# A change to a kernel

A Trainium2 kernel in raw Bass. Each change is traced through the code before it is run; then its result is given, and at the end why.

## The inputs

From the reference program:

~~~python
kernel_name = 'mk_prb_d1_jaxref_r4_0c5936'
_drawn_inputs = setup_inputs
def setup_inputs(seed: int=0):
    np.random.seed(seed)
    _w = jnp.asarray
    def _L0_attn_setup():
        import jax, jax.numpy as jnp
        import numpy as np
        HIDDEN = 512
        KEY = 512
        EPS = 1e-05
        key = jax.random.key(seed)
        k1, k2, k3 = jax.random.split(key, 3)
        B, S = (4, 512)
        x = jax.random.normal(k1, (B, S, HIDDEN), dtype=jnp.float32)
        bq = 1.0 / np.sqrt(HIDDEN)
        qkv = jax.random.uniform(k2, (HIDDEN, KEY * 3), minval=-bq, maxval=bq, dtype=jnp.float32)
        bo = 1.0 / np.sqrt(KEY)
        o_proj = jax.random.uniform(k3, (KEY, HIDDEN), minval=-bo, maxval=bo, dtype=jnp.float32)
        gamma = jnp.ones((HIDDEN,), dtype=jnp.float32)
        beta = jnp.zeros((HIDDEN,), dtype=jnp.float32)
        return {'x': x, 'qkv': qkv, 'o_proj': o_proj, 'gamma': gamma, 'beta': beta}
    _L0_attn_in = _L0_attn_setup()
    def _L0_ffn_setup():
        import jax, jax.numpy as jnp
        import numpy as np
        def _sparsify_2to4(h):
            B, S, I = h.shape
            g = h.reshape(B, S, I // 4, 4)
            a = jnp.abs(g)
            _, idx = jax.lax.top_k(a, 2)
            pos = jnp.arange(4)
            mask = (pos == idx[..., 0:1]) | (pos == idx[..., 1:2])
            return (g * mask.astype(g.dtype)).reshape(B, S, I)
        key = jax.random.key(seed)
        k1, k2, k3, k4 = jax.random.split(key, 4)
        B, S, H, I = (4, 512, 512, 2048)
        x = jax.random.normal(k1, (B, S, H), dtype=jnp.float32)
        w_gate = jax.random.normal(k2, (H, I), dtype=jnp.float32) / np.sqrt(H)
        w_up = jax.random.normal(k3, (H, I), dtype=jnp.float32) / np.sqrt(H)
        w_down = jax.random.normal(k4, (I, H), dtype=jnp.float32) / np.sqrt(I)
        return {'x': x, 'w_gate': w_gate, 'w_up': w_up, 'w_down': w_down}
    _L0_ffn_in = _L0_ffn_setup()
    _d = {'L0_attn_x': _L0_attn_in['x'], 'L0_attn_qkv': _L0_attn_in['qkv'], 'L0_attn_o_proj': _L0_attn_in['o_proj'], 'L0_attn_gamma': _L0_attn_in['gamma'], 'L0_attn_beta': _L0_attn_in['beta'], 'L0_ffn_w_gate': _L0_ffn_in['w_gate'], 'L0_ffn_w_up': _L0_ffn_in['w_up'], 'L0_ffn_w_down': _L0_ffn_in['w_down']}
    _x0 = _d['L0_attn_x']
    _d['L0_attn_x'] = jax.random.normal(jax.random.fold_in(jax.random.key(seed), 1), (1, 2048, 512), dtype=_x0.dtype)
    del _x0
    return _d
def setup_inputs(seed=0):
    import zlib
    import numpy as np
    out = dict(_drawn_inputs(seed))
    spreads = {'L0_attn_gamma': (1.0, 0.6), 'L0_attn_beta': (0.0, 0.526)}
    factors = {'L0_attn_qkv': 3.124, 'L0_attn_o_proj': 2.993}
    for name, (base, spread) in spreads.items():
        noise = np.random.default_rng([zlib.crc32(name.encode()), seed]).standard_normal(out[name].shape)
        drawn = base * np.exp(spread * noise) if base else spread * noise
        out[name] = jnp.asarray(drawn.astype(out[name].dtype))
    for name, factor in factors.items():
        out[name] = (out[name] * factor).astype(out[name].dtype)
    return out
~~~

## The kernel

This version passes the check below. Parts that the changes do not touch are left out, as marked.

~~~python
import concourse.bass as bass
from concourse import mybir
from contextlib import ExitStack
ALU = mybir.AluOpType
ACT = mybir.ActivationFunctionType
AX = mybir.AxisListType
F32 = mybir.dt.float32
F32R = mybir.dt.float32r
BF16 = mybir.dt.bfloat16
P = 128
W = 512
EPS = 1e-5
# ... lines 13 to 17 left out
def attention_ffn(nc, x, x_t, qkv_t, o_proj, gamma, beta, w_units, w_down, out):
    _, S, D = x.shape
    KT = D // P
    NT = S // P
    NCH = S // W
    TC = W // P
    G = 4
    NJ = w_down.shape[0] // (G * P)
    SCALE = float(D) ** -0.5
    assert D == W and KT == TC == NCH == G == NJ
# ... lines 28 to 34 left out
    row_stats_dram = nc.dram_tensor("row_stats", (NCH, 4, TC, P), F32, kind="Internal").ap()
    xn_dram = nc.dram_tensor("xn_t", (NCH, KT, P, W), F32, kind="Internal").ap()
# ... lines 37 to 39 left out
    N_Q = 2 * NQ
    ND = N_Q
# ... lines 42 to 46 left out
    xh_pre, xh, z, z_round, v = ([fills(kind, c) for c in range(NCH)] for kind in ("xh_pre", "xh", "z", "z_round", "v"))
    x_stats, x_rstd, x_scale, row_turn, row_copy, xw_load, row_store, row_spread, xt_load, xn_store = (
        [(kind, c, 0) for c in range(NCH)] for kind in ("x_stats", "x_rstd", "x_scale", "row_turn", "row_copy", "xw_load", "row_store",
                                                        "row_spread", "xt_load", "xn_store"))
    stat = [fills("stat", c) for c in range(NCH)]
    xn = [fills("xn", c)[0:2] for c in range(NCH)]
    exp = [("exp", n, 0) for n in range(NT)]
    hi, lo = ([fills(kind, m) for m in range(4)] for kind in ("split_hi", "split_lo"))
    steps = [step for k in range(3) for step in (hi[0][k], hi[1][k], lo[0][k], lo[1][k], qk_round[k])]
# ... lines 56 to 60 left out
    steps += [step for k in range(KT) for step in (*xh_pre[0][k + 1:k + 2], xh[0][k], z_round[0][k])]
    steps += [*vo, *stat[1][0:2], *z[0], *stat[1][2:4], x_stats[1], x_rstd[1], xw_load[3], v[0][0],
              ("scores", 0, 0), exp[0], x_scale[1], row_copy[1], v[0][1], row_turn[1], row_store[1], row_spread[1]]
    before = {3: [z_round[1][0]]}
# ... lines 65 to 86 left out
    def wide_units(c):
        whole = [*range(TC * c)]
        return whole[2 * TC:] + whole[:2 * TC] + [*range(TC * c, TC * (c + 1))]
    def wide_parts(c):
        own = TC * c
        return [(0,), (1,), *((u, u + 1) for u in range(2, own + TC, 2))]
# ... lines 93 to 95 left out
    def softmax(c, after, behind):
        last = len(wide_parts(c)) - 1
        order = [shift[c][0], exp_wide[c][0], *after.get(-1, []), shift[c][1], split[c][0], *after.get(0, []), shift[c][2], exp_wide[c][1]]
        for j in range(1, last + 1):
# ... lines 100 to 124 left out
    def score_spans(i):
        spans = [(keys[0], len(keys)) for keys in key_tiles(i)]
# ... lines 127 to 134 left out
    def unit_cols(c, u):
        return max(0, u - TC * c) * P
    def own_at(c, u):
        return sum(W - unit_cols(c, i) for i in range(TC * c, u))
# ... lines 139 to 148 left out
        elif kind in ("qk_weight", "vo_weight", "z", "v"):
            prod_no[kind, n, k] = len(prod_no)
            split_no[kind, n, k] = len(split_no)
    PROD_RING, TURN_RING, PT_RING = 4, 3, 2
    SUM_BANK = 1
    assert all(prod_no["v", c, 0] % PROD_RING == prod_no["z", c, 0] % PROD_RING == 0 for c in WIDE)
    with ExitStack() as ctx:
        def sem(name):
            return ctx.enter_context(nc.semaphore(name))
        KB = 1024
        base = (nc.sbuf_base + 31) // 32 * 32
        def at(name, offset, shape, dt):
            return nc.alloc_sbuf_tensor_at(name, shape, dt, offset=base + offset)
        bank = [ctx.enter_context(nc.psum_tensor(f"bank{b}", [P, W], F32)) for b in range(8)]
        prod_bank, turn_bank, o_bank = bank[0:4], bank[4:7], bank[7]
        def product_bank(no):
# ... lines 165 to 171 stand in the diff
        xh_raw = [at(f"xh_raw{c}", (32 + 8 * c) * KB, [P, KT, W], F32) for c in range(NCH)]
        v_hi = [at(f"v_hi{c}", (64 + 8 * c) * KB, [P, TC, D], F32R) for c in range(NCH)]
# ... lines 174 to 180 stand in the diff
        first_raw = at("first_raw", 144 * KB, [P, 2, G * W], F32)
# ... lines 182 to 188 stand in the diff
                                                              ("max_rows", (116, 22), [P, TC, P])))
        sum_pair, max_all = ({c: at(f"{name}{c}", o[c - 2] * KB, shape, F32) for c in WIDE}
                             for name, o, shape in (("sum_pair", (136, 168), [P, 2, W]), ("max_all", (140, 172), [P, W])))
        rows_late = at("rows_late", 156 * KB, [P, 2, W], F32)
        rows_wide = at("rows_wide", 88 * KB, [P, 2, TC, P], F32)
        spread = [at(f"spread{c}", o * KB, [P, 4, W], F32) for c, o in enumerate((48, 24, 56, 88))]
        warm = at("warm", 160 * KB, [P, W], BF16)
        X_hi = [at(f"X_hi{o}", 8 * o * KB, [P, 2, W], F32R) for o in range(NOP)]
        X_lo = [at(f"X_lo{o}", (8 * o + 4) * KB, [P, 2, W], F32R) for o in range(NOP)]
        b12_apart, b22_apart, t1_apart = (at(name, 8 * o * KB, [P, 2, W], F32) for name, o in (("b12_apart", B11), ("b22_apart", T2), ("t1_apart", T3)))
        X_raw = [at(f"X_raw{o}", (8 * o + 4) * KB, [P, 2, W], F32) for o in range(NOP)]
        beats_a, beats_b = at("beats_a", 160 * KB, [P, 2, W], BF16), at("beats_b", 162 * KB, [P, 2, W], BF16)
        beats_c, pair_sum = at("beats_c", 164 * KB, [P, 2, W], BF16), at("pair_sum", 166 * KB, [P, 2, W], BF16)
        wset = [at("wset0", 128 * KB, [P, 4, 2, NOP, P], F32R), at("wset1", 64 * KB, [P, 4, 2, NOP, P], F32R)]
        wsum = [at("wsum0", 128 * KB, [P, 4, 2, NOP, P], F32), at("wsum1", 64 * KB, [P, 4, 2, NOP, P], F32)]
        wsum_early = at("wsum_early", 160 * KB, [P, 4, NOP, P], F32)
# ... lines 205 to 211 left out
        hs_lo = [at(f"hs_lo{r}", o * KB, [P, W], F32R) for r, o in enumerate((156, 158, 92, 94))]
        mag_apart = at("mag_apart", 144 * KB, [P, G, W], F32)
        last_at = ((0, 8, 32), (64, 72, 80))
        last_mag = [at(f"last_mag{i}", o[0] * KB, [P, G, W], F32) for i, o in enumerate(last_at)]
        last_hi = [at(f"last_hi{i}", o[1] * KB, [P, G, W], F32R) for i, o in enumerate(last_at)]
        last_lo = [[at(f"last_lo{i}_{r}", (o[2] + 2 * r) * KB, [P, W], F32R) for r in range(G)] for i, o in enumerate(last_at)]
# ... lines 218 to 220 left out
        def small(name, cols, dt=F32):
            o = small_end[0]
            n = 1
            for c in cols:
                n *= c
            small_end[0] += (4 * n + 31) // 32 * 32
            return at(name, o, [P, *cols], dt)
        ident, causal, causal_t = small("ident", [P]), small("causal", [P]), small("causal_t", [P])
# ... lines 229 to 233 left out
        radicand = small("radicand", [NCH, 2, TC])
        rows_turned_t = small("rows_turned_t", [P])
        row_stat = small("row_stat", [NCH, 4, TC, 1])
        one_rstd, neg_mean_rstd = small("one_rstd", [NT]), small("neg_mean_rstd", [NT])
        part_max = small("part_max", [2, NCH + 1])
        row_max, neg_max = small("row_max", [2]), small("neg_max", [2])
        row_sum, inv_sum = small("row_sum", [NT]), small("inv_sum", [NT])
        turned = [(xT_hi[2], xT_lo[2]), (xT_hi[3], xT_lo[3]), (v_hi[1], v_lo[1]), (v_hi[0], v_lo[0])]
        affine_loaded = sem("affine_loaded")
        xw_loaded, xt_loaded = [sem("xw0_loaded"), sem("xw1_loaded")], [sem(f"xt_loaded{c}") for c in range(NCH)]
        row_stat_stored, spread_loaded, spread0_loaded = sem("row_stat_stored"), sem("spread_loaded"), sem("spread0_loaded")
        xn_stored = [sem(f"xn_stored{c}") for c in range(NCH)]
# ... lines 246 to 255 left out
        xn_scaled, xn_ready = sem("xn_scaled"), [sem(f"xn_ready{c}") for c in range(NCH)]
        turn_full, turn_hi, turn_free = sem("turn_full"), sem("turn_hi"), sem("turn_free")
        prod_full, prod_hi, prod_free = sem("prod_full"), sem("prod_hi"), sem("prod_free")
        vec_step = sem("vec_step")
# ... lines 260 to 266 left out
        wide_full, wide_kept, max_folded = sem("wide_full"), sem("wide_kept"), sem("max_folded")
# ... lines 268 to 282 left out
        block = ctx.enter_context(nc.Block())
# ... lines 284 to 322 left out
        def raw_unit(c, u, lo=False):
            own = TC * c
            if u < min(own, 2 * TC):
                return (wide_lo if lo else wide_raw)[:, u, :]
            if u < own:
                return (more_lo if lo else more_raw)[:, u - 2 * TC, :]
            a = own_at(c, u)
            return (own_lo if lo else own_raw)[:, a:a + W - unit_cols(c, u)]
        def raw_part(c, j, lo=False):
            units, own = wide_parts(c)[j], TC * c
            u, n = units[0], len(units)
            if u < min(own, 2 * TC):
                return (wide_lo if lo else wide_raw)[:, u:u + n, :].rearrange("p u w -> p (u w)")
            if u < own:
                return (more_lo if lo else more_raw)[:, u - 2 * TC:u - 2 * TC + n, :].rearrange("p u w -> p (u w)")
            a, b = own_at(c, u), own_at(c, u + n)
            return (own_lo if lo else own_raw)[:, a:b]
        def hi_part(c, j):
            width = sum(W - unit_cols(c, u) for u in wide_parts(c)[j])
# ... lines 342 to 352 left out
        @block.sync
        def _(sp):
# ... lines 355 to 398 left out
            for kind, n, k in steps:
# ... lines 400 to 402 left out
                elif kind == "xt_load":
                    if n == 1:
                        sp.wait_ge(prod_full, prod_no["qk_weight", 0, KT - 1] + 1)
                    elif n == 2:
                        sp.wait_ge(xn_ready[1], 2)
                    else:
                        sp.wait_ge(stats_ready, NCH)
# ... lines 410 to 434 left out
                elif kind == "rows_load" and n >= NT - 2:
                    sp.wait_ge(prod_full, prod_no["v", NCH - 1, KT - 1] + 1)
                    sp.dma_start(row_slot(n), x_tiles[n]).then_inc(rows_loaded[n % 2], 16)
                elif kind == "X_load":
                    sp.wait_ge(wide_full, N_UNITS)
# ... lines 440 to 446 left out
                elif kind == "w_load":
                    sp.wait_ge(prod_full, len(prod_no))
# ... lines 449 to 512 left out
        @block.gpsimd
        def _(pool):
            nc.gpsimd.memset(ident[:], 0.0).then_inc(pool_step, 1)
            nc.gpsimd.memset(causal[:], 0.0).then_inc(pool_step, 1)
# ... lines 517 to 521 left out
            nc.gpsimd.affine_select(out=causal[:], in_=causal[:], compare_op=ALU.is_ge, fill=MASKED, base=0,
# ... lines 523 to 525 left out
            done = 4
            for kind, n, k in steps:
                if kind == "x_rstd":
                    own = slice(n * TC, (n + 1) * TC)
                    pool.wait_ge(stats_ready, n + 1)
                    var = mean_var[:, own, 1]
                    nc.gpsimd.tensor_scalar(radicand[:, n, 0, :], var, EPS, None, ALU.add).then_inc(pool_step, 1)
                    nc.gpsimd.tensor_scalar(radicand[:, n, 1, :], var, 1.0 + EPS, EPS * EPS, ALU.mult, ALU.add).then_inc(pool_step, 1)
                    done += 2
                    pool.wait_ge(pool_step, done)
                    nc.gpsimd.tensor_tensor(row_stat[:, n, 0:4:2, :, 0], radicand[:, n, :, :], neg_half[:], ALU.pow).then_inc(rstd_ready, 1)
        @block.tensor
        def _(pe):
            def three(dst, pairs, **flags):
                for n, ((l_hi, l_lo), (r_hi, r_lo)) in enumerate(pairs):
                    pe.matmul(dst, l_hi, r_hi, start=(n == 0 and flags.get("first", True)), stop=False)
# ... lines 542 to 547 stand in the diff
            def cols(t, k, a, b):
                return t[0][:, k, a:b], t[1][:, k, a:b]
            def product(kind, n, k, lhs, a, rhs, amid=0, other=None):
                pairs, dst = [(cols(lhs, q, a, a + P), cols(rhs, q, 0, W)) for q in range(KT)], bank_of_product(prod_no[kind, n, k])[:]
                if amid:
                    three(dst, pairs[:amid], last=False)
                    other(n)
                three(dst, pairs[amid:], first=(amid == 0)).then_inc(prod_full, 1)
            def keys_of(t, count, q):
                c, b = divmod(t, TC)
                if b + count <= TC:
                    return xT_hi[c][:, q, b * P:(b + count) * P], xT_lo[c][:, q, b * P:(b + count) * P]
                assert (c, b, count) == (0, TC - 1, 2)
                a, far = (c * KT + q) * W + b * P, KT * W - b * P
                hi, lo = (wide[:, a:a + 2 * far].rearrange("p (b w) -> p b w", w=far)[:, :, 0:P] for wide in keys_all)
                return hi, lo
# ... lines 564 to 569 stand in the diff
                three(dst, [(cols((zg_hi, zg_lo), q, a, a + P), keys_of(t, count, q)) for q in range(KT)]).then_inc(prod_full, 1)
            def row_bank_free(no):
                if no < TURN_RING:
                    pe.wait_ge(prod_free, 2 * KT)
            def turn_rows(n):
                c = 0 if n == 1 else n
                no = turn_no["row_turn", n]
                if no >= TURN_RING:
                    pe.wait_ge(turn_free, no - TURN_RING + 1)
                row_bank_free(no)
                pe.wait_ge(scale_ready, n + 1)
                pe.transpose(turn_bank[no % TURN_RING][0:(n + 1 - c) * 4 * TC, 0:P], row_stat[:, c:n + 1, :, :, :].rearrange("p c v t o -> p (c v t o)"),
                             ident[:]).then_inc(turn_full, 1)
            def turn_probs(n, g):
                no = turn_no["probs", n, g]
                dst_bank = turn_bank[no % TURN_RING]
# ... lines 586 to 588 left out
                for b, t in enumerate(key_tiles(n)[g]):
                    last = pe.transpose(dst_bank[:, b * P:(b + 1) * P], raw[:, n % 2, t * P:(t + 1) * P], ident[:])
                last.then_inc(turn_full, 1)
            def turn_head(n):
                pe.wait_ge(exp_ready, n + 1)
                for g in range(len(key_tiles(n))):
                    turn_probs(n, g)
            def attend_group(n, g):
                keys, slot = key_tiles(n)[g], group_no[n, g] % PT_RING
                pe.wait_ge(turn_free, turn_no["probs", n, g] + 1)
                three(attended_bank(n)[:], [((pT_hi[:, slot, b * P:(b + 1) * P], pT_lo[:, slot, b * P:(b + 1) * P]),
                                   (v_hi[g][:, b, :], v_lo[g][:, b, :])) for b, t in enumerate(keys)],
                      first=(g == 0), last=(g == len(key_tiles(n)) - 1)).then_inc(group_attended, 1)
            def wide_scores(c, u):
                t, a, seen = wide_units(c)[u], unit_cols(c, u), units_ahead[c]
                if u < PROD_RING:
                    pe.wait_ge(prod_free, prod_no["z", c, KT - 1] + 1 if c == WIDE[0] else prod_no["v", c - 1, KT - 1] + 1)
                    if c > WIDE[0] and u == SUM_BANK:
                        pe.wait_ge(sums_read, c - WIDE[0])
# ... lines 608 to 613 stand in the diff
                    last = pe.transpose(dst[:, b * P:(b + 1) * P], src(b), ident[:])
                last.then_inc(signal, 1)
            def turn_max(c):
                pe.wait_ge(rows_ready, TC * c)
                pe.wait_ge(turn_free, len(turn_no))
                pe.wait_ge(max_folded, c - WIDE[0] + 1)
                turn_four(bank[4], lambda b: max_one[c][:, b * P:(b + 1) * P], max_turned)
            def spread_max(c):
                pe.wait_ge(max_rows_ready, c - WIDE[0] + 1)
                turn_four(bank[5], lambda b: max_rows[c][:, b, :], max_spread)
            def turn_sums(c):
                if c == WIDE[-1]:
                    pe.wait_ge(prod_free, len(prod_no))
                else:
                    pe.wait_ge(prod_free, prod_no["v", c, KT - 1] + 1)
                pe.wait_ge(sums_ready, c - WIDE[0] + 1)
                turn_four(prod_bank[SUM_BANK], lambda b: sum_pair[c][:, 0, b * P:(b + 1) * P], sums_turned)
            def meet_values(c, j):
                pe.wait_ge(wide_ready, parts_ahead[c] + j + 1)
                a = 0
                for u in wide_parts(c)[j]:
                    t, skip = wide_units(c)[u], unit_cols(c, u)
                    hi, lo = hi_part(c, j)[:, a:a + W - skip], raw_unit(c, u, True)
                    a += W - skip
                    for b in range(skip // P, TC):
                        x = b * P - skip
                        last = three(bank[4 + b][:], [((hi[:, x:x + P], lo[:, x:x + P]), (v_hi[t // TC][:, t % TC, :], v_lo[t // TC][:, t % TC, :]))],
                                     first=(u == 0), last=(u == TC * c + b))
                        if u == TC * c + b:
                            last = last.then_inc(tile_met, 1)
                if j < len(wide_parts(c)) - 1:
                    last.then_inc(met, 1)
            def part(of, n, m, q, lhs, left, rhs, right):
                no = prod_no[of, n, m]
                first = q == 0 and left == right == 0
                if first and products_ahead(no):
                    pe.wait_ge(prod_free, products_ahead(no))
                return pe.matmul(product_bank(no)[:], lhs[left][:, q, m * P:(m + 1) * P], rhs[right][:, q, :],
                                 start=first, stop=(q == KT - 1 and right == 1))
            def whole_parts(of, n, q, lhs, rhs):
                for m in range(KT):
                    part(of, n, m, q, lhs, 0, rhs, 0)
                    part(of, n, m, q, lhs, 1, rhs, 0)
                    part(of, n, m, q, lhs, 0, rhs, 1).then_inc(prod_full, 1)
            def weight_round(of, q, left, right):
# ... lines 659 to 677 left out
                for m in range(KT):
                    last = part(of, 0, m, q, lhs, 0, rhs, 1)
                    if q == KT - 1:
                        last.then_inc(prod_full, 1)
            def z_round(n, q):
                lhs, rhs = (mu_hi, mu_lo), (xT_hi[n], xT_lo[n])
                pe.wait_ge(prod_free, prod_no["qk_weight", 0, KT - 1] + 1)
# ... lines 685 to 691 left out
                for m in range(KT):
                    if n == WIDE[-1] and q == 0:
                        pe.wait_ge(wide_kept, units_ahead[n] - PROD_RING + 1 + m)
# ... lines 695 to 707 left out
            for kind, n, k in steps:
# ... lines 709 to 716 left out
                elif kind == "x_turn":
                    pe.wait_ge(prod_free, 2)
                    for i in range(2):
                        pe.wait_ge(rows_wide_ready, i + 1)
                        for t in range(TC):
                            last = pe.transpose(bank[i][:, t * P:(t + 1) * P], rows_wide[:, i, t, :], ident[:])
                        last.then_inc(rows_turned, 1)
                elif kind == "v":
                    pe.wait_ge(prod_free, prod_no["vo_weight", 0, KT - 1] + 1)
                    pe.wait_ge(xh_ready, KT * (n + 1))
                    if n == WIDE[-1]:
                        pe.wait_ge(wide_kept, N_UNITS - PROD_RING + 1 + k)
                        product(kind, n, k, (xT_hi[n], xT_lo[n]), k * P, (vo_hi, vo_lo), *((3, turn_max), (2, spread_max), (), ())[k])
                        continue
                    product(kind, n, k, (xT_hi[n], xT_lo[n]), k * P, (vo_hi, vo_lo))
                elif kind == "scores":
                    pe.wait_ge(prod_free, prod_no["z", n // TC, KT - 1] + 1)
# ... lines 734 to 737 left out
                elif kind == "attend":
                    if n >= 1:
                        pe.wait_ge(rows_ready, n)
                    else:
                        pe.wait_ge(prod_free, 2 * KT)
                    pe.wait_ge(prod_free, prod_no["v", n // TC, n % TC] + 1)
# ... lines 744 to 751 left out
                elif kind == "meet":
                    u = wide_parts(n)[k][-1]
                    if u >= TC * n:
                        pe.wait_ge(prod_free, prod_no["v", n, u - TC * n] + 1)
# ... lines 756 to 758 left out
            pe.wait_ge(prod_free, len(prod_no))
            pe.wait_ge(turn_free, len(turn_no))
            def block_product(m, n, w_op, x_op, dst, first):
                for kt in range(2):
# ... lines 763 to 766 left out
                    last = pe.matmul(dst[:], u[:, 1, :], x_hi, start=False, stop=(kt == 1), skip_group_check=True)
                last.then_inc(full[m], 1)
            def gate_up(n):
                X, Y, Z = bank[0:2], bank[2:4], bank[4:6]
# ... lines 771 to 815 left out
            def bank_free(i, t):
                no, last = TC * i + t, N_Q - 1
# ... lines 818 to 820 left out
                elif i == ND - 3:
                    if t == 2:
                        pe.wait_ge(silu_ready, 4 * last + 1)
                    else:
                        pe.wait_ge(hid_ready, 4 * last + 1)
                elif i == ND - 1:
                    if t == 0:
                        pe.wait_ge(silu_ready, 4 * last + 3)
                    elif t == 1:
                        pe.wait_ge(hid_ready, 4 * last + 3)
                    else:
                        pe.wait_ge(summed[t - 2], 2 * last + 2)
            def down_part(i, t, r):
# ... lines 834 to 838 left out
                last = pe.matmul(dst, s_lo, d_h, start=False, stop=(r == G - 1 and i != ND - 3))
                if r == G - 1:
                    last.then_inc(down_full, 1)
            def last_part(dst, r, a):
# ... lines 843 to 847 left out
                last = pe.matmul(dst, s_lo, d_h, start=False, stop=(r == G - 1))
                if r == G - 1:
                    last.then_inc(down_full, 1)
# ... lines 851 to 888 left out
        @block.scalar
        def _(act):
# ... lines 891 to 895 left out
            def probs_hi(n, g):
# ... lines 897 to 901 left out
                nc.scalar.copy(pT_hi[:, gno % PT_RING, 0:width], turn_bank[no % TURN_RING][:, 0:width]).then_inc(turn_hi, 1)
            def operands_hi(q, m):
# ... lines 904 to 906 left out
                nc.scalar.copy(wset[q % 2][:, m, 0, :, :], sums_at(q, m)).then_inc(w_hi, 1)
            def down_hi(j, some=range(2)):
                for h in some:
                    act.wait_ge(dw_loaded[h], 16 * (j + 1))
                    nc.scalar.copy(dw_at(j)[:, h, 0, :, :], dw_raw_at(j)[:, h, 1, :, :]).then_inc(dw_hi, 1)
            def X_halves(p, some):
                for o in some:
# ... lines 914 to 929 left out
                    nc.scalar.copy(X_hi[o][:], (t1_apart if p and o == T1 else X_raw[o])[:]).then_inc(X_hi_ready, 1)
            act.dma_start(w_raw(0, 0)[:, 0:P], qkv_tiles[0, 0][:, 0:P]).then_inc(left_quarter_loaded, 16)
            for kind, n, k in steps:
                if kind == "split_hi" and (n, k) in ((0, 0), (1, 1)):
                    pass
                elif kind == "split_hi" and (n, k) == (1, 0):
                    act.wait_ge(w_loaded[1][0], 16)
                    nc.scalar.copy(turned[1][0][:, 0, 0:W // 2], w_raw(1, 0)[:, 0:W // 2]).then_inc(w_hi_ready[1], 1)
                elif kind == "split_hi":
                    act.wait_ge(w_loaded[n][k], 16)
                    nc.scalar.copy(turned[n][0][:, k, :], w_raw(n, k)).then_inc(w_hi_ready[n], 1)
                elif kind == "xh":
# ... lines 942 to 948 left out
                    nc.scalar.activation(xT_hi[n][:, k, :], xh_raw[n][:, k, :], ACT.Identity, bias=beta_t[:, k:k + 1]).then_inc(xh_hi_ready, 1)
                elif kind == "x_turn":
                    act.wait_ge(rows_turned, 2)
                    for i in range(2):
                        nc.scalar.copy(spread[0][:, 2 + i, :], bank[i][:]).then_inc(rows_kept, 1)
                elif kind in ("qk_weight", "vo_weight", "z") or (kind == "v" and n < NCH - 1) or kind == "v_keep":
                    kind = "v" if kind == "v_keep" else kind
                    no = prod_no[kind, n, k]
                    dst = {"qk_weight": mu_hi, "vo_weight": vo_hi, "z": zg_hi, "v": v_hi[n]}[kind]
                    act.wait_ge(prod_full, no + 1)
                    if (kind, n, k) == ("v", 2, 0):
                        act.wait_ge(stats_ready, 3)
                    if (kind, n, k) == ("v", NCH - 1, 0):
                        act.wait_ge(xn_ready[n], 2)
                    nc.scalar.copy(dst[:, k, :], product_bank(no)[:]).then_inc(prod_hi, 1)
                elif kind == "w_hi":
                    operands_hi(n, k)
                elif kind == "rows_store" and n < OLD:
                    act.wait_ge(rows_ready, n + 1)
                    act.dma_start(resid_dram[n], rows[:, n % 2, :]).then_inc(resid_stored, 16)
                elif kind == "rows_load" and 2 <= n < OLD + 2:
                    act.wait_ge(resid_stored, 16 * (n - 1))
                    act.dma_start(rows[:, n % 2, :], x_tiles[n]).then_inc(rows_loaded[n % 2], 16)
                elif kind == "head":
                    for g in range(len(key_tiles(n))):
                        probs_hi(n, g)
                elif kind == "exp":
# ... lines 976 to 982 stand in the diff
                        act.wait_ge(prod_full, prod_no["z", NCH - 1, KT - 1] + 1)
                    nc.scalar.copy(max_all[n][:], bank[5][:]).then_inc(max_kept, 1)
                elif kind == "exp_wide":
                    act.wait_ge(shifted, parts_ahead[n] + k + 1)
                    nc.scalar.activation(raw_part(n, k), raw_part(n, k), ACT.Exp, scale=SCALE).then_inc(exp_made, 1)
                elif kind == "split":
                    act.wait_ge(exp_made, parts_ahead[n] + k + 1)
                    if k >= 3:
                        act.wait_ge(met, met_ahead[n] + k - 1)
                    nc.scalar.copy(hi_part(n, k), raw_part(n, k)).then_inc(wide_hi_ready, 1)
                elif kind == "X_hi":
                    X_halves(0, X_ORDER[n:n + 1])
            def snapshot(m, n, fill, src, dst, wait_hid, wait_hs):
                act.wait_ge(full[m], FILLS * n + fill)
                if wait_hid:
# ... lines 998 to 1000 left out
                nc.scalar.copy(dst[:], src[:]).then_inc(kept[m], 1)
            def magnitude(i, r):
                nc.scalar.activation(mag_at(i)[:, r, :], unit_of(down_half[i], r)[:], ACT.Abs).then_inc(mag_ready, 1)
            def kept_hi(i, some=range(G)):
                if i == ND - 3:
                    act.wait_ge(down_full, TC * i)
                for r in some:
                    act.wait_ge(picked, G * i + r + 1)
                    nc.scalar.copy(hs_hi_at(i)[:, r, :], unit_of(down_half[i], r)[:]).then_inc(hs_hi_ready, 1)
# ... lines 1010 to 1106 left out
        @block.vector
        def _(dve):
            made, inverse_made = [0], {}
            def step(ins):
                made[0] += 1
                ins.then_inc(vec_step, 1)
                return made[0]
# ... lines 1114 to 1119 left out
            def sums(q, some=(0, 1, 2, 3)):
# ... lines 1121 to 1124 left out
                nc.vector.tensor_tensor(s1, s3, a22, ALU.add).then_inc(w_step, 1)
# ... lines 1126 to 1139 left out
            def row_step(n):
                slot = row_slot(n)
                dve.wait_ge(rows_loaded[n % 2], 16 * (n // 2 + 1))
                rows_scaled = step(nc.vector.tensor_scalar(slot, slot, one_rstd[:, n:n + 1], neg_mean_rstd[:, n:n + 1], ALU.mult, ALU.add))
                dve.wait_ge(vec_step, inverse_made[n])
                dve.wait_ge(vec_step, rows_scaled)
# ... lines 1146 to 1149 left out
                nc.vector.scalar_tensor_tensor(out=slot, in0=attended_bank(n)[:], scalar=inv_sum[:, n:n + 1], in1=slot,
                                               op0=ALU.mult, op1=ALU.add).then_inc(rows_ready, 1)
            def X_sum(dst, a, b):
                nc.vector.tensor_tensor(dst[:], a[:], b[:], ALU.subtract).then_inc(X_summed, 1)
            def X_lo_half(p, i):
                o = X_order(p)[i]
                dve.wait_ge(X_hi_ready, NOP * p + i + 1)
                src = t1_apart if p and o == T1 else X_raw[o]
                nc.vector.tensor_tensor(X_lo[o][:], src[:], X_hi[o][:].bitcast(F32), ALU.subtract).then_inc(X_ready, 1)
# ... lines 1159 to 1172 left out
                dve.wait_ge(full[1], FILLS * (NQ - 1) + F_P4)
                X_sum(X_raw[T4], X_raw[B21], X_raw[T2])
            wide_done, sums_done = {}, {}
            def largest(c, u):
                own, seen, half = TC * c, units_ahead[c], max_pair[c]
                if u < own:
                    if u % 2 == 0 or u == 1:
                        return
                    pair = raw_part(c, u // 2 + 1)
                    dve.wait_ge(wide_kept, seen + u + 1)
                    if u == 3:
                        first_two = wide_raw[:, 0:2, :].rearrange("p u w -> p (u w)")
                        wide_done[c] = step(nc.vector.tensor_tensor(two_halves(half), first_two, pair, ALU.max))
                    else:
                        dve.wait_ge(vec_step, wide_done[c])
                        wide_done[c] = step(nc.vector.tensor_tensor(two_halves(half), two_halves(half), pair, ALU.max))
# ... lines 1189 to 1194 stand in the diff
            def shift_part(c, j):
                if j == 0:
                    dve.wait_ge(max_kept, c - WIDE[0] + 1)
                units = wide_parts(c)[j]
                if units[0] < TC * c:
                    n = len(units)
                    block = raw_part(c, j).rearrange("p (u w) -> p u w", w=W)
                    nc.vector.tensor_tensor(block, block, max_all[c][:].rearrange("p (o w) -> p o w", o=1).broadcast_to((P, n, W)),
                                            ALU.subtract).then_inc(shifted, 1)
                    return
                for u in units:
                    last = nc.vector.tensor_tensor(raw_unit(c, u), raw_unit(c, u), max_all[c][:, unit_cols(c, u):W], ALU.subtract)
                last.then_inc(shifted, 1)
            def add_part(c, j):
                sums, units = sum_pair[c], wide_parts(c)[j]
                dve.wait_ge(exp_made, parts_ahead[c] + j + 1)
                if j < 2:
                    sums_done[c] = step(nc.vector.tensor_copy(sums[:, j, :], raw_part(c, j)))
                    return
                dve.wait_ge(vec_step, sums_done[c])
                if units[0] < TC * c:
                    sums_done[c] = step(nc.vector.tensor_tensor(two_halves(sums), two_halves(sums), raw_part(c, j), ALU.add))
                    return
                for u in units:
                    half = sums[:, u % 2, unit_cols(c, u):W]
                    sums_done[c] = step(nc.vector.tensor_tensor(half, half, raw_unit(c, u), ALU.add))
# ... lines 1221 to 1228 left out
            for kind, n, k in steps:
# ... lines 1230 to 1244 left out
                elif kind == "stat":
# ... lines 1246 to 1249 left out
                    stats_made = step(nc.vector.bn_stats(stats[:, k, :], xw[n % 2][:, k, :]))
                elif kind == "x_stats":
                    dve.wait_ge(vec_step, stats_made)
                    for t in range(TC):
                        last = nc.vector.bn_aggr(mean_var[:, n * TC + t, :], stats[:, t, :])
                    last.then_inc(stats_ready, 1)
                elif kind == "x_scale":
                    dve.wait_ge(rstd_ready, n + 1)
                    own = slice(n * TC, (n + 1) * TC)
                    mean, rstd = mean_var[:, own, 0], row_stat[:, n, 0, :, 0]
                    nc.vector.scalar_tensor_tensor(out=row_stat[:, n, 1, :, 0], in0=mean, scalar=-1.0, in1=rstd, op0=ALU.mult, op1=ALU.mult)
                    nc.vector.tensor_scalar(one_rstd[:, own], rstd, 1.0, None, ALU.add)
                    nc.vector.scalar_tensor_tensor(out=neg_mean_rstd[:, own], in0=mean, scalar=-1.0, in1=rstd, op0=ALU.mult, op1=ALU.mult)
# ... lines 1263 to 1269 left out
                elif kind == "xh_pre":
# ... lines 1271 to 1278 left out
                    part, src, gain = xh_raw[n][:, k, :], xt_raw[n][k // 2][:, k % 2, :], gamma_t[:, k:k + 1]
                    scale_row, shift_row = spread[n][:, 2, :], spread[n][:, 3, :]
                    done = step(nc.vector.scalar_tensor_tensor(out=part, in0=src, scalar=gain, in1=scale_row, op0=ALU.mult, op1=ALU.mult))
                    dve.wait_ge(vec_step, done)
                    nc.vector.scalar_tensor_tensor(out=part, in0=shift_row, scalar=gain, in1=part, op0=ALU.mult,
                                                   op1=ALU.add).then_inc(xh_scaled, 1)
                elif kind == "xn":
# ... lines 1286 to 1288 left out
                    done = step(nc.vector.tensor_tensor(t[:], t[:], row_over(n, 0), ALU.mult))
                    dve.wait_ge(vec_step, done)
                    nc.vector.tensor_tensor(t[:], t[:], row_over(n, 1), ALU.add).then_inc(xn_ready[n], 1)
# ... lines 1292 to 1302 left out
                elif kind == "xh":
                    dve.wait_ge(xh_hi_ready, KT * n + k + 1)
                    nc.vector.scalar_tensor_tensor(out=xT_lo[n][:, k, :], in0=xh_raw[n][:, k, :], scalar=beta_t[:, k:k + 1],
                                                   in1=xT_hi[n][:, k, :].bitcast(F32), op0=ALU.add, op1=ALU.subtract).then_inc(xh_ready, 1)
                elif kind in ("qk_weight", "vo_weight", "z") or (kind == "v" and n < NCH - 1) or kind == "v_keep":
                    kind = "v" if kind == "v_keep" else kind
                    no = prod_no[kind, n, k]
                    dst_hi, dst_lo = {"qk_weight": (mu_hi, mu_lo), "vo_weight": (vo_hi, vo_lo), "z": (zg_hi, zg_lo),
# ... lines 1311 to 1313 left out
                        dve.wait_ge(xn_stored[0 if n == 2 else n], 32)
                    nc.vector.tensor_tensor(dst_lo[:, k, :], product_bank(no)[:], dst_hi[:, k, :].bitcast(F32),
                                            ALU.subtract).then_inc(prod_free, 1)
                elif kind == "scores":
                    spans, slot, parts = score_spans(n), n % 2, 0
                    if n >= 2:
                        dve.wait_ge(exp_ready, n - 1)
                    for g, (first, count) in enumerate(spans):
                        no = prod_no[kind, n, g]
                        src = prod_bank[no % PROD_RING]
                        dve.wait_ge(prod_full, no + 1)
                        full_w = count * P - (P if g == len(spans) - 1 else 0)
                        if full_w:
                            last = nc.vector.tensor_scalar(raw[:, slot, first * P:first * P + full_w], src[:, 0:full_w], 1.0, None, ALU.mult,
                                                           ALU.max, accum_out=part_max[:, slot, parts:parts + 1])
                            parts += 1
# ... lines 1330 to 1336 stand in the diff
                    done = step(nc.vector.reduce_max(row_max[:, slot:slot + 1], part_max[:, slot, 0:parts + 1], AX.X))
                    dve.wait_ge(vec_step, done)
                    nc.vector.tensor_scalar(neg_max[:, slot:slot + 1], row_max[:, slot:slot + 1], -SCALE, None,
                                            ALU.mult).then_inc(max_ready, 1)
                elif kind == "head":
                    for g in range(len(key_tiles(n))):
                        probs_lo(n, g)
                    inverse_made[n] = step(nc.vector.reciprocal(inv_sum[:, n:n + 1], row_sum[:, n:n + 1]))
                elif kind == "block_sum":
                    b11, b12, b22, b21 = blocks_of(0)
                    for c in (0, 1):
                        dve.wait_ge(xn_stored[c], 32)
                    nc.vector.tensor_tensor(b11[:], b12[:], b11[:], ALU.subtract).then_inc(block_summed, 1)
                    dve.wait_ge(block_summed, 1)
                    nc.vector.tensor_tensor(b12[:], b22[:], b12[:], ALU.subtract).then_inc(block_summed, 1)
                    dve.wait_ge(block_summed, 2)
# ... lines 1353 to 1357 left out
                elif kind == "max_fold":
                    dve.wait_ge(vec_step, wide_done[n])
                    nc.vector.tensor_tensor(max_one[n][:], max_pair[n][:, 0, :], max_pair[n][:, 1, :], ALU.max).then_inc(max_folded, 1)
                elif kind == "max_turn":
                    dve.wait_ge(max_turned, n - WIDE[0] + 1)
                    done = step(nc.vector.reduce_max(wide_max[:], bank[4][:].rearrange("p (b k) -> p b k", k=P), AX.X))
                    dve.wait_ge(vec_step, done)
# ... lines 1365 to 1368 left out
                elif kind == "split":
                    add_part(n, k)
                    dve.wait_ge(wide_hi_ready, parts_ahead[n] + k + 1)
                    dve.wait_ge(vec_step, sums_done[n])
                    nc.vector.tensor_tensor(raw_part(n, k, True), raw_part(n, k), hi_part(n, k).bitcast(F32), ALU.subtract).then_inc(wide_ready, 1)
                    if k == len(wide_parts(n)) - 1:
                        nc.vector.tensor_tensor(sum_pair[n][:, 0, :], sum_pair[n][:, 0, :], sum_pair[n][:, 1, :], ALU.add).then_inc(sums_ready, 1)
                elif kind == "sum_turn":
                    dve.wait_ge(sums_turned, n - WIDE[0] + 1)
                    own = slice(n * TC, (n + 1) * TC)
                    nc.vector.reduce_sum(row_sum[:, own], prod_bank[SUM_BANK][:].rearrange("p (b k) -> p b k", k=P), AX.X).then_inc(sums_read, 1)
                    dve.wait_ge(sums_read, n - WIDE[0] + 1)
                    done = step(nc.vector.reciprocal(inv_sum[:, own], row_sum[:, own]))
                    for t in range(n * TC, (n + 1) * TC):
                        inverse_made[t] = done
# ... lines 1384 to 1387 left out
            def add_sum(m, n, src, fill, dst, snaps):
                dve.wait_ge(full[m], FILLS * n + fill)
                dve.wait_ge(kept[m], 3 * n + snaps)
                nc.vector.tensor_tensor(dst[:], src[:], dst[:], ALU.add).then_inc(summed[m], 1)
# ... lines 1392 to 1402 left out
            def add_down(i, t):
# ... lines 1404 to 1408 left out
                nc.vector.tensor_tensor(acc[:, tile, :], down_bank(i, t)[:], acc[:, tile, :], ALU.add).then_inc(added, 1)
# ... lines 1410 to 1418 left out
            def count_beats(i):
                picks = i * PICK
                dve.wait_ge(pick_step, picks + 4)
                nc.vector.tensor_tensor(pair_sum[:], beats_b[:], beats_c[:], ALU.add).then_inc(pick_step, 1)
                dve.wait_ge(pick_step, picks + 5)
                nc.vector.tensor_tensor(beats_b[:, 0, :], beats_b[:, 0, :], beats_c[:, 1, :], ALU.add).then_inc(pick_step, 1)
                nc.vector.tensor_tensor(beats_b[:, 1, :], beats_b[:, 1, :], beats_c[:, 0, :], ALU.add).then_inc(pick_step, 1)
                dve.wait_ge(pick_step, picks + 7)
                nc.vector.tensor_tensor(pair_sum[:, 0, :], pair_sum[:, 0, :], beats_a[:, 0, :], ALU.add).then_inc(pick_step, 1)
                nc.vector.tensor_tensor(pair_sum[:, 1, :], pair_sum[:, 1, :], beats_a[:, 0, :], ALU.subtract).then_inc(pick_step, 1)
                nc.vector.tensor_tensor(beats_b[:, 0, :], beats_a[:, 1, :], beats_b[:, 0, :], ALU.subtract).then_inc(pick_step, 1)
                nc.vector.tensor_tensor(beats_b[:, 1, :], beats_b[:, 1, :], beats_a[:, 1, :], ALU.add).then_inc(pick_step, 1)
# ... lines 1431 to 1579 left out
            for k, a in enumerate((0, W // 2)):
                dve.wait_ge(down_full, TC * ND + k)
                nc.vector.tensor_tensor(acc[:, tile, a:a + W // 2], last_halves[k], acc[:, tile, a:a + W // 2], ALU.add).then_inc(added, 1)
# ... lines 1583 to 1614 left out
~~~

## The check

Each version is built for the chip and then run in the instruction-level simulator with its race detector on. The run must end, and the outputs must be finite and agree with the reference within bounds. A version can fail by a data race, a semaphore race, a deadlock, NaN or inf, wrong values, a read of memory that it has not written, or a refusal by the build. The simulator fills memory that was never written with NaN and refuses most reads of bytes that still belong to an earlier tile.

## Change 1, to the kernel above

~~~diff
--- before.py
+++ after.py
@@ -165,7 +165,8 @@
             return bank[no] if KT <= no < 2 * KT else prod_bank[no % PROD_RING]
         def products_ahead(no):
             return 0 if no < 2 * KT else no - 2 * KT + 1 if no < 3 * KT else no - PROD_RING + 1
-        keys_all = [at(name, o * KB, [P, NCH * KT * W], F32R) for name, o in (("xT_hi", 0), ("xT_lo", 32))]
+        keys_both = at("xT", 0, [P, 2, NCH * KT * W], F32R)
+        keys_all = [keys_both[:, h, :] for h in range(2)]
         xT_hi, xT_lo = ([wide[:, c * KT * W:(c + 1) * KT * W].rearrange("p (k w) -> p k w", w=W) for c in range(NCH)] for wide in keys_all)
         xt_raw = [[at(f"xt_raw{c}_{h}", o * KB, [P, 2, W], F32) for h, o in enumerate(pair)]
                   for c, pair in enumerate(((112, 116), (16, 20), (24, 28), (120, 124)))]
@@ -174,7 +175,8 @@
         v_lo = [at(f"v_lo{c}", (96 + 8 * c) * KB, [P, TC, D], F32R) for c in range(NCH)]
         mu_hi, mu_lo = at("mu_hi", 128 * KB, [P, KT, W], F32R), at("mu_lo", 136 * KB, [P, KT, W], F32R)
         vo_hi, vo_lo = at("vo_hi", 144 * KB, [P, KT, W], F32R), at("vo_lo", 152 * KB, [P, KT, W], F32R)
-        zg_hi, zg_lo = at("zg_hi", 160 * KB, [P, KT, W], F32R), at("zg_lo", 168 * KB, [P, KT, W], F32R)
+        zg_both = at("zg", 160 * KB, [P, 2, KT * W], F32R)
+        zg_hi, zg_lo = (zg_both[:, h, :].rearrange("p (k w) -> p k w", w=W) for h in range(2))
         raw = at("raw", 176 * KB, [P, 2, G * W], F32)
         rows = at("rows", 192 * KB, [P, 2, W], F32)
         pT_hi, pT_lo = at("pT_hi", 196 * KB, [P, PT_RING, W], F32R), at("pT_lo", 200 * KB, [P, PT_RING, W], F32R)
@@ -182,7 +184,8 @@
         xw = [at(f"xw{i}", o * KB, [P, TC, D], F32) for i, o in enumerate((80, 120))]
         wide_raw, wide_lo = at("wide_raw", 176 * KB, [P, 2 * TC, W], F32), at("wide_lo", 176 * KB, [P, 2 * TC, W], F32R)
         more_raw, more_lo = at("more_raw", 48 * KB, [P, TC, W], F32), at("more_lo", 48 * KB, [P, TC, W], F32R)
-        own_raw, own_lo = at("own_raw", 196 * KB, [P, 5 * W // 2], F32), at("own_lo", 196 * KB, [P, 5 * W // 2], F32R)
+        OWN_W = 5 * W // 2
+        own_raw, own_lo = at("own_raw", 196 * KB, [P, OWN_W + P], F32), at("own_lo", 196 * KB, [P, 5 * W // 2], F32R)
         wide_hi = {c: at(f"wide_hi{c}", o * KB, [P, 2, 2 * W], F32R) for c, o in ((2, 128), (3, 160))}
         max_pair, max_one, max_rows = ({c: at(f"{name}{c}", o[c - 2] * KB, shape, F32) for c in WIDE}
                                        for name, o, shape in (("max_pair", (112, 16), [P, 2, W]), ("max_one", (118, 20), [P, W]),
@@ -542,6 +545,16 @@
                     pe.matmul(dst, l_hi, r_lo, start=False, stop=False)
                     last = pe.matmul(dst, l_lo, r_hi, start=False, stop=(n == len(pairs) - 1 and flags.get("last", True)))
                 return last
+            def narrow(bank_of, pairs):
+                both, own = bank_of[:, 0:2 * P].rearrange("p (h w) -> p h w", w=P), bank_of[:, 0:P]
+                for n, (l_hi, l_lo, r_both) in enumerate(pairs):
+                    if n < len(pairs) - 1:
+                        pe.matmul(both, l_hi, r_both, start=(n == 0), stop=False)
+                        pe.matmul(own, l_lo, r_both[:, 0, :], start=False, stop=False)
+                    else:
+                        pe.matmul(own, l_lo, r_both[:, 0, :], start=False, stop=False)
+                        last = pe.matmul(both, l_hi, r_both, start=False, stop=True)
+                return last
             def bank_of_product(no):
                 pe.wait_ge(prod_free, products_ahead(no))
                 return product_bank(no)
@@ -564,6 +577,9 @@
             def score_product(n, g):
                 t, count = score_spans(n)[g]
                 no, a = prod_no["scores", n, g], n % TC * P
+                if n == 0:
+                    narrow(bank_of_product(no), [(*cols((zg_hi, zg_lo), q, 0, P), keys_both[:, :, q * W:q * W + P]) for q in range(KT)]).then_inc(prod_full, 1)
+                    return
                 dst = bank_of_product(no)[:, 0:count * P]
                 if t // TC != (t + count - 1) // TC:
                     dst = dst.rearrange("p (b w) -> p b w", w=P)
@@ -608,6 +624,9 @@
                 else:
                     pe.wait_ge(wide_kept, seen + u - PROD_RING + 1)
                 keys = [(hi[:, :], lo[:, :]) for hi, lo in (keys_of(t, 1, q) for q in range(KT))]
+                if W - a == P:
+                    narrow(prod_bank[u % PROD_RING], [(*keys[q], zg_both[:, :, q * W + a:(q + 1) * W]) for q in range(KT)]).then_inc(wide_full, 1)
+                    return
                 three(prod_bank[u % PROD_RING][:, 0:W - a], [(keys[q], (zg_hi[:, q, a:W], zg_lo[:, q, a:W])) for q in range(KT)]).then_inc(wide_full, 1)
             def turn_four(dst, src, signal):
                 for b in range(TC):
@@ -976,7 +995,10 @@
                     exponentials(n)
                 elif kind == "wide":
                     act.wait_ge(wide_full, units_ahead[n] + k + 1)
-                    nc.scalar.copy(raw_unit(n, k), prod_bank[k % PROD_RING][:, 0:W - unit_cols(n, k)]).then_inc(wide_kept, 1)
+                    if W - unit_cols(n, k) == P:
+                        nc.scalar.copy(own_raw[:, OWN_W - P:OWN_W + P], prod_bank[k % PROD_RING][:, 0:2 * P]).then_inc(wide_kept, 1)
+                    else:
+                        nc.scalar.copy(raw_unit(n, k), prod_bank[k % PROD_RING][:, 0:W - unit_cols(n, k)]).then_inc(wide_kept, 1)
                 elif kind == "max_keep":
                     act.wait_ge(max_spread, n - WIDE[0] + 1)
                     if n == WIDE[0]:
@@ -1189,6 +1211,9 @@
                     return
                 block, a = raw_unit(c, u), unit_cols(c, u)
                 dve.wait_ge(wide_kept, seen + u + 1)
+                if W - a == P:
+                    whole = step(nc.vector.tensor_tensor(block, block, own_raw[:, OWN_W:OWN_W + P], ALU.add))
+                    dve.wait_ge(vec_step, whole)
                 masked = step(nc.vector.tensor_tensor(block[:, 0:P], block[:, 0:P], causal_t[:], ALU.add))
                 dve.wait_ge(vec_step, masked)
                 wide_done[c] = step(nc.vector.tensor_tensor(half[:, u % 2, a:W], half[:, u % 2, a:W], block, ALU.max))
@@ -1330,7 +1355,12 @@
                             if g < len(spans) - 1:
                                 last.then_inc(prod_free, 1)
                     diagonal = raw[:, slot, n * P:(n + 1) * P]
-                    nc.vector.tensor_tensor(diagonal, src[:, full_w:full_w + P], causal[:], ALU.add).then_inc(prod_free, 1)
+                    if n == 0:
+                        done = step(nc.vector.tensor_tensor(diagonal, src[:, 0:P], causal[:], ALU.add))
+                        dve.wait_ge(vec_step, done)
+                        nc.vector.tensor_tensor(diagonal, src[:, P:2 * P], diagonal, ALU.add).then_inc(prod_free, 1)
+                    else:
+                        nc.vector.tensor_tensor(diagonal, src[:, full_w:full_w + P], causal[:], ALU.add).then_inc(prod_free, 1)
                     dve.wait_ge(prod_free, prod_no[kind, n, len(spans) - 1] + 1)
                     done = step(nc.vector.reduce_max(part_max[:, slot, parts:parts + 1], diagonal, AX.X))
                     dve.wait_ge(vec_step, done)
~~~

### Trace

1. Hunks in order.
- `keys_both` [P,2,8192] F32R at 0 replaces two separate tensors; `keys_all` becomes two views of it.
- `zg_both` [P,2,2048] at 160 KB; `zg_hi`, `zg_lo` become views.
- `own_raw` grows from 1280 to 1408 columns at 196 KB; `own_lo` stays.
- PE: `narrow` is added, writing 256 columns of one product bank.
- PE: `score_product` uses it for n == 0.
- PE: `wide_scores` uses it where `W - a == P`.
- ACT: the `wide` copy of that unit takes 256 columns into `own_raw[:, 1152:1408]`.
- DVE: `largest` adds the tail to the block, one more `vec_step`.
- DVE: `scores` with n == 0 does two adds, one more `vec_step`.

2. Addresses. One key half is 4\*4\*512 = 8192 elements, 32 KB, so view 0 covers 0-32 KB and view 1 covers 32-64 KB, the old offsets. One zg half is 2048 elements, 8 KB: 160 and 168 KB, the old ones. `keys_of` slices and rearranges `wide`; in its crossing case a = q\*512+384, far = 1664, end at q=3 is 1920+3328 = 5248, under 8192. The zg views are indexed `[:, k, :]` and `.bitcast(F32)`, as the `xT_hi` views already are. No byte moves.

3. Does the larger `own_raw` reach foreign bytes? 1408\*4 = 5632 B, so it ends at 201.5 KB. `pT_hi` is 2\*512\*4 = 4 KB, 196-200; `pT_lo` is 200-204. The new 201-201.5 KB is `pT_lo` slot 0, columns 256:384. The old last unit already covered 200.5-201, columns 128:256 of that slot. Every group writes `0:width`, so a group touching 256:384 also touches 128:256, through the same DVE write. On PE the b=2 matmuls come after b=1, but the ACT copy waits `wide_full`, raised by a later matmul, and the Trainium skill's TensorE page states that matmuls start and complete in program order. Earlier attends are therefore finished, provided they precede the wide unit; attends after it would meet `own_raw` columns over `pT_hi` as well, which was so before. Printed tensors show no other owner of 201-201.5 KB. Lines 205 to 211 and 218 to 220, which place further buffers, are left out.

4. `narrow` arithmetic. With four pairs, q=0: `both` = l_hi × [r_hi, r_lo] with start=True over columns 0:256; then `own` += l_lo × r_hi on columns 0:128. The same for q=1,2. At q=3 the `own` matmul is first and `both` with stop=True is last. Columns 0:128 hold hi·hi + lo·hi, columns 128:256 hold hi·lo. The three terms of `three` are all present, split over two halves.

5. Do the bits allow this? The start matmul clears the bank's bits and sets those of all 256 columns, so each later write accumulates, `own` on a subset included. No second start occurs in the bank before the last. The closing matmul covers all 256 columns, so no opened column stays outside the one marked stop. 256 columns are 1 KB, within a bank. The moving operand is [P,2,128], two free dimensions, legal in size (256 ≤ 512), and F32R on both sides.

6. Scores n=0. `score_spans(0)` starts from tile 0; its `diagonal` lies in columns 0:128 and `full_w` becomes 128-128 = 0 for the single tile. `keys_both[:, :, q*W:q*W+P]` is chunk 0, row q, columns 0:128 of hi and lo, equal to `keys_of(0,1,q)`. The left operand `cols(..., q, 0, P)` matches a = 0. Is the lo half ready at the first matmul, which now reads it earlier? The `scores` step waits `prod_free` of the last z product, and z itself consumed `xT_lo[0]`; the zg_lo write raises that `prod_free`. Ready.

7. Bank reuse for n=0: `bank_of_product(no)` waits until the previous product of the bank is freed, and that freeing DVE read covers the whole bank. The new columns 128:256 are free too.

8. DVE n=0: `done = step(src[:,0:P] + causal)`, wait, then `src[:,P:2P] + diagonal` with `prod_free`. Each has one PSUM input, satisfying the PSUM page's limit. The vector-engine page warns that the drain does not make a same-engine read-after-write safe; `dve.wait_ge(vec_step, done)` closes that. `prod_free` is raised only by the second read, so PE cannot refill early and the count stays one per product. The following `reduce_max` waits `prod_free` at no+1, which the second add raises. Masked entries get a finite small term added to MASKED; unmasked entries get the full score.

9. Wide unit. `unit_cols` = 384 at u = 4c+3: u=11 for c=2, u=15 for c=3. Both use `prod_bank[3]`. First trip c=2,u=8 has a=0 and goes to `three`; u=10 has width 256 and also does; only u=11 and 15 take `narrow`. `zg_both[:, :, q*W+384:(q+1)*W]` is [P,2,128]. The stationary operand is the key hi/lo, the same orientation as before. At u=11 PE waits `wide_kept` ≥ seen+8, so unit 7, the former user of bank 3, is copied. At u=15 it is seen+12, unit 11 copied. Closed.

10. Could zg be overwritten under the wider read? `wide_hi3` at 160 KB and `sum_pair3` at 168 KB overlay it. They are written in `split`, after `shifted`, after `max_kept`, itself after the fold over all wide units. z of chunk 3 replacing zg waits `prod_full` from later PE work. The narrow unit ends before either.

11. Key overlay: `max_pair3` sits at 16-20 KB, xT_hi chunk 2. `wide_units(3)` puts tiles 8..11 first; u=15 is tile 15, chunk 3. The n=0 view strides 8192 elements and touches only 0-8 KB and 32-40 KB in actual bytes. No reader is moved onto overwritten keys.

12. ACT copy: `own_at(c, 4c+3)` = 512+384+256 = 1152 = OWN_W - P. Source columns 0:256, both written by `narrow`; destination [1152:1408], 256 columns. Condition `W - unit_cols(n, k) == P` is the same as PE's, so no unit is read in the wrong form. One `wide_kept` per unit remains.

13. `largest`: the wait `wide_kept` ≥ seen+u+1 precedes the new add, which reads 1280:1408 and updates the block. `dve.wait_ge(vec_step, whole)` stands before the masking add, and `masked` before the max. `vec_step` values come from `made[0]`, so printed later waits shift with it. An absolute wait on another engine would be in left-out lines; none is printed.

14. Does c=3 overwrite the tail before DVE reads it for c=2? The DVE read precedes `max_folded` of c=2, which `turn_max` awaits, then `max_spread`, ACT's `max_keep`, and the later u=15 copy. Closed. `raw_part` of the last own pair ends at `own_at(c, u+2)` = 1280, so exp, sums and `own_lo` never see the tail.

15. Weighing. No printed line yields a fault. The riskiest access is the ACT write to 201-201.5 KB over `pT_lo`, closed by `act.wait_ge(wide_full, ...)` after in-order attends; the nested accumulation regions come next, closed by the 256-column start and stop. Some doubt remains for buffers placed in the left-out lines. The forecast is a pass.

Verdict before the run: it passes the check (chance of passing: 86 in 100).

### Result

The version passed the check. It also gave the right result on a Trainium2 chip.

## Why change 1 passed

A near version read memory that it had not written, or went out of bounds:

~~~text
RuntimeError: Attempt to read data for sbuf tensor keys_both_77 (id: 34) accessed memory that's potentially conflicting with
  - xT_hi_49 (line 161, 
~~~

From that version to this one:

~~~diff
--- before.py
+++ after.py
@@ -166,5 +166,6 @@
         def products_ahead(no):
             return 0 if no < 2 * KT else no - 2 * KT + 1 if no < 3 * KT else no - PROD_RING + 1
-        keys_all = [at(name, o * KB, [P, NCH * KT * W], F32R) for name, o in (("xT_hi", 0), ("xT_lo", 32))]
+        keys_both = at("xT", 0, [P, 2, NCH * KT * W], F32R)
+        keys_all = [keys_both[:, h, :] for h in range(2)]
         xT_hi, xT_lo = ([wide[:, c * KT * W:(c + 1) * KT * W].rearrange("p (k w) -> p k w", w=W) for c in range(NCH)] for wide in keys_all)
         xt_raw = [[at(f"xt_raw{c}_{h}", o * KB, [P, 2, W], F32) for h, o in enumerate(pair)]
@@ -175,7 +176,6 @@
         mu_hi, mu_lo = at("mu_hi", 128 * KB, [P, KT, W], F32R), at("mu_lo", 136 * KB, [P, KT, W], F32R)
         vo_hi, vo_lo = at("vo_hi", 144 * KB, [P, KT, W], F32R), at("vo_lo", 152 * KB, [P, KT, W], F32R)
-        zg_hi, zg_lo = at("zg_hi", 160 * KB, [P, KT, W], F32R), at("zg_lo", 168 * KB, [P, KT, W], F32R)
-        keys_both = at("keys_both", 0, [P, 2, NCH * KT * W], F32R)
-        zg_both = at("zg_both", 160 * KB, [P, 2, KT * W], F32R)
+        zg_both = at("zg", 160 * KB, [P, 2, KT * W], F32R)
+        zg_hi, zg_lo = (zg_both[:, h, :].rearrange("p (k w) -> p k w", w=W) for h in range(2))
         raw = at("raw", 176 * KB, [P, 2, G * W], F32)
         rows = at("rows", 192 * KB, [P, 2, W], F32)
~~~

The place that could most easily break is the name under which the joint operands are read. `narrow` takes a moving operand that spans the hi and lo halves: `keys_both[:, :, q * W:q * W + P]` for tile 0, and `zg_both[:, :, q * W + a:(q + 1) * W]` for units 11 and 15.

The near version placed `keys_both` at offset 0 as a further tensor, while the key writes still went to the separate `xT_hi` and `xT_lo`. Its message refuses a read of `keys_both_77` because the bytes conflict with `xT_hi_49`. The address was right, but the bytes belonged to another tensor.

Here `keys_all = [keys_both[:, h, :] for h in range(2)]` makes `xT_hi` and `xT_lo` views of the tensor that is read. `zg_hi, zg_lo = (zg_both[:, h, :]...)` does the same for zg, whose near form likely would have been refused next (not run).

The deciding rule comes from the check's text and the message: most reads may not meet bytes that still belong to another tile. It is a checker rule, since both versions put the halves at the same addresses: 0 and 32 KB, 160 and 168 KB.

The arithmetic holds too. Columns 0:128 gather hi·hi and lo·hi, columns 128:256 the third term, and DVE adds both.

The trace in hindsight. The forecast was right. 

Step 2 decided it: the key and zg halves are views at unchanged offsets. It closed on "No byte moves", which covers addresses but not ownership by name. The near version moved no byte either and was refused, so the closing fact is the view lines, which steps 1 and 2 mention without that reason.

Steps 4, 8 and 12 recount correctly, 1152 = 1280 - 128 included.

Step 3 rested on left-out placements and on attends preceding the wide unit ("provided they precede"). Step 6 leaned on the partly hidden `score_spans`, step 13 on hidden waits. The simulator pass settles these doubts for the simulator; the correct chip result shows no harm in that run.

To carry over. When a change reads two existing buffers through one joint access pattern, check that the writes which supply the bytes it reads go through views of that same tensor; matching addresses alone do not satisfy the simulator. Earlier writes under other names, such as `xh_raw` at 32 KB, are allowed once the views have overwritten them.
